# A change to a kernel

A Trainium2 kernel in Tile for eight cores. Each change is traced through the code before it is run; then its result is given, and at the end why.

## The inputs

From the reference program:

~~~python
kernel_name = 'mk_decoder_postln_d1_seqx_r4_7a6ce6'
~~~

The reference program's inputs, by name, type and shape, before any split over the cores:

~~~text
x: bfloat16 [4, 512, 256]
ctx_1024: bfloat16 [4, 512, 256]
L0_attn_Wq: bfloat16 [256, 256]
L0_attn_bq: bfloat16 [256]
L0_attn_Wk: bfloat16 [256, 256]
L0_attn_bk: bfloat16 [256]
L0_attn_Wv: bfloat16 [256, 256]
L0_attn_bv: bfloat16 [256]
L0_attn_Wo: bfloat16 [256, 256]
L0_attn_bo: bfloat16 [256]
L0_xattn_Wq: bfloat16 [256, 256]
L0_xattn_bq: bfloat16 [256]
L0_xattn_Wk: bfloat16 [256, 256]
L0_xattn_bk: bfloat16 [256]
L0_xattn_Wv: bfloat16 [256, 256]
L0_xattn_bv: bfloat16 [256]
L0_xattn_Wo: bfloat16 [256, 256]
L0_xattn_bo: bfloat16 [256]
L0_ffn_gate_w: bfloat16 [256, 8]
L0_ffn_gate_b: bfloat16 [8]
L0_ffn_w1: bfloat16 [8, 256, 1024]
L0_ffn_b1: bfloat16 [8, 1024]
L0_ffn_w2: bfloat16 [8, 1024, 256]
L0_ffn_b2: bfloat16 [8, 256]
L0_ffn_ws1: bfloat16 [256, 1024]
L0_ffn_bs1: bfloat16 [1024]
L0_ffn_ws2: bfloat16 [1024, 256]
L0_ffn_bs2: bfloat16 [256]
~~~

## The kernel

This version passes the check below.

~~~python
import ml_dtypes
import numpy as np
from contextlib import ExitStack
import concourse.bass as bass
from concourse import mybir
F32 = mybir.dt.float32
BF = mybir.dt.bfloat16
U32 = mybir.dt.uint32
AF = mybir.ActivationFunctionType
ALU = mybir.AluOpType
AX = mybir.AxisListType
PE = mybir.EngineType.PE
ACT = mybir.EngineType.Activation
NEG = -1e30
def input_shard_spec():
    return {
        "x": (("core_a", "core_b"), None, None),
        "ctx_1024": (("core_a", "core_b"), None, None),
    }
def _const_ident():
    return np.eye(128, dtype=np.float32).astype(ml_dtypes.bfloat16)
def _const_bf():
    k = np.arange(128)[:, None]
    q = np.arange(128)[None, :]
    utri = (k <= q).astype(np.float32)
    ones = np.ones((128, 128), np.float32)
    iota = np.tile(np.arange(1, 129, dtype=np.float32)[None, :], (128, 1))
    iota8 = np.tile(np.arange(8, dtype=np.float32)[None, :], (128, 1))
    return np.concatenate([utri, ones, iota, iota8], axis=1).astype(ml_dtypes.bfloat16)
def _const_mask():
    m = np.zeros((2, 128, 4, 256), np.float32)
    p = np.arange(128)
    for h in range(2):
        for t in range(2):
            qpos = ((3 - t) if h else t) * 128 + p
            for kb in range(4):
                kpos = kb * 128 + p
                m[h, :, kb, t * 128:(t + 1) * 128] = np.where(kpos[:, None] > qpos[None, :], NEG, 0.0)
    return m.reshape(2, 128, 1024).astype(ml_dtypes.bfloat16)
def _const_f32():
    p = np.arange(128)
    even = ((p // 16) % 2 == 0).astype(np.float32)
    return np.stack([even, 1.0 - even, np.full(128, 1e-5, np.float32), np.zeros(128, np.float32)], axis=1)
def kernel(tc, ins, outs):
    nc = tc.nc
    out = outs[0]
    V, S, T, G, P = nc.vector, nc.scalar, nc.tensor, nc.gpsimd, nc.sync
    id_d = nc.inline_tensor(_const_ident(), name="cident")
    cb_d = nc.inline_tensor(_const_bf(), name="cbf")
    cm_d = nc.inline_tensor(_const_mask(), name="cmask")
    cf_d = nc.inline_tensor(_const_f32(), name="cf32")
    with ExitStack() as es:
        sb = es.enter_context(tc.sbuf_pool(name="sb", bufs=1))
        wk = es.enter_context(tc.sbuf_pool(name="wk", bufs=2))
        es.enter_context(tc.manual_schedule(engines={PE, ACT}))
        pools = ExitStack()
        cur = {}
        def phase(name, n_big, n_sm):
            pools.close()
            cur["p"] = pools.enter_context(tc.psum_pool(name=name, bufs=1, reuse_waits="tile"))
            cur["n"] = (n_big, n_sm)
        def sm(name, dt=F32):
            return cur["p"].tile([128, 512 if dt is F32 else 1024], dt, name=name, tag="sm", bufs=cur["n"][1])
        def big(name):
            return cur["p"].tile([128, 2, 512], F32, name=name, tag="big", bufs=cur["n"][0])
        phase("psA", 0, 8)
        x = ins["x"]
        ctx = ins["ctx_1024"]
        def wview(key):
            return ins[key].rearrange("(c p) n -> p c n", p=128)
        def wtile(nm):
            return sb.tile([128, 2, 256], BF, name=nm)
        xs = sb.tile([128, 4, 256], BF, name="xs")
        P.dma_start(out=xs[:], in_=x[0, :, :].rearrange("(t p) n -> p t n", p=128))
        ident = sb.tile([128, 128], BF, name="ident")
        S.dma_start(out=ident[:], in_=id_d[:, :])
        wk1, wq1, wv1, wo1 = wtile("wk1"), wtile("wq1"), wtile("wv1"), wtile("wo1")
        S.dma_start(out=wk1[:], in_=wview("L0_attn_Wk"))
        S.dma_start(out=wq1[:], in_=wview("L0_attn_Wq"))
        S.preload_act_table_set("natural_log_exp_and_others")
        brow1 = sb.tile([6, 128], BF, name="brow1")
        for i, key in enumerate(("L0_attn_bk", "L0_attn_bq", "L0_attn_bv")):
            G.dma_start(out=brow1[2 * i:2 * i + 2, :], in_=ins[key].rearrange("(a b) -> a b", b=128))
        h_t = T.partition_id() % 2
        h_g = G.partition_id() % 2
        mask = sb.tile([128, 4, 256], BF, name="mask")
        G.dma_start(out=mask[:], in_=cm_d[bass.ds(h_g, 1), :, :].rearrange("a p (k n) -> (a p) k n", k=4))
        P.dma_start(out=wv1[:], in_=wview("L0_attn_Wv"))
        P.dma_start(out=wo1[:], in_=wview("L0_attn_Wo"))
        cb = sb.tile([128, 392], BF, name="cb")
        P.dma_start(out=cb[:], in_=cb_d[:, :])
        utri = cb[:, 0:128]
        ones = cb[:, 128:256]
        iota = cb[:, 256:384]
        iota8 = cb[:, 384:392]
        orow = sb.tile([1, 4 * 256 + 8], BF, name="orow")
        rows = ("L0_attn_bo", "L0_xattn_bv", "L0_xattn_bo", "L0_ffn_bs2")
        def orow_load(i):
            G.dma_start(out=orow[:, i * 256:(i + 1) * 256], in_=ins[rows[i]].rearrange("(a b) -> a b", a=1))
        orow_load(0)
        xo = sb.tile([128, 2, 256], BF, name="xo")
        for t in range(2):
            G.dma_start(out=xo[:, t, :], in_=x[0, bass.ds(h_g * ((3 - 2 * t) * 128) + t * 128, 128), :])
        cs = sb.tile([128, 4, 256], BF, name="cs")
        P.dma_start(out=cs[:], in_=ctx[0, :, :].rearrange("(t p) n -> p t n", p=128))
        xw = sb.tile([128, 4, 2, 256], BF, name="xw")
        for i, key in enumerate(("L0_xattn_Wk", "L0_xattn_Wv", "L0_xattn_Wq", "L0_xattn_Wo")):
            P.dma_start(out=xw[:, i], in_=wview(key))
        brow2 = sb.tile([76, 128], BF, name="brow2")
        cf = sb.tile([128, 4], F32, name="cf")
        G.dma_start(out=cf[:], in_=cf_d[:, :])
        r = 0
        brofs = {}
        for key, n in (("L0_xattn_bq", 2), ("L0_xattn_bk", 2), ("L0_ffn_bs1", 8)):
            G.dma_start(out=brow2[r:r + n, :], in_=ins[key].rearrange("(a b) -> a b", b=128))
            brofs[key] = r
            r += n
        G.dma_start(out=brow2[r:r + 64, :], in_=ins["L0_ffn_b1"].rearrange("e (a b) -> (e a) b", b=128))
        brofs["L0_ffn_b1"] = r
        nb2 = r + 64
        for i in range(1, 4):
            orow_load(i)
        G.dma_start(out=orow[:, 1024:1032], in_=ins["L0_ffn_gate_b"].rearrange("(a b) -> a b", a=1))
        gw = sb.tile([128, 2, 8], BF, name="gw")
        P.dma_start(out=gw[:], in_=wview("L0_ffn_gate_w"))
        b2 = sb.tile([8, 256], BF, name="b2")
        P.dma_start(out=b2[:], in_=ins["L0_ffn_b2"][:, :])
        ws1 = sb.tile([128, 2, 1024], BF, name="ws1")
        P.dma_start(out=ws1[:], in_=wview("L0_ffn_ws1"))
        ws2 = sb.tile([128, 8, 256], BF, name="ws2")
        P.dma_start(out=ws2[:], in_=ins["L0_ffn_ws2"].rearrange("(m p) n -> p m n", p=128))
        w1 = []
        w2 = []
        for e2 in range(4):
            a = sb.tile([128, 2, 2, 1024], BF, name=f"w1_{e2}")
            P.dma_start(out=a[:], in_=ins["L0_ffn_w1"][2 * e2:2 * e2 + 2].rearrange("e (c p) n -> p e c n", p=128))
            b = sb.tile([128, 2, 8, 256], BF, name=f"w2_{e2}")
            P.dma_start(out=b[:], in_=ins["L0_ffn_w2"][2 * e2:2 * e2 + 2].rearrange("e (m p) n -> p e m n", p=128))
            w1 += [a[:, 0], a[:, 1]]
            w2 += [b[:, 0], b[:, 1]]
        zz = sb.tile([128, 512], BF, name="zz")
        V.memset(zz[:], 0.0)
        def warm(n, w=512):
            pz = sm("pz")
            for _ in range(n):
                T.matmul(pz[:, 0:w], lhsT=zz[:, 0:128], rhs=zz[:, 0:w], start=True, stop=True, skip_group_check=True)
        warm(6)
        xT = sb.tile([128, 2, 512], BF, name="xT")
        for c in range(2):
            pt = sm("pt_x", BF)
            for t in range(4):
                T.transpose(pt[:, t * 128:(t + 1) * 128], xs[:, t, c * 128:(c + 1) * 128], ident[:])
            (S.copy if c else V.tensor_copy)(out=xT[:, c, :], in_=pt[:, 0:512])
        bcol1 = sb.tile([128, 6], F32, name="bcol1")
        pt = sm("pt_b1", BF)
        T.transpose(pt[:, 0:6], brow1[:, :], ident[0:6, 0:6])
        V.tensor_copy(out=bcol1[:], in_=pt[:, 0:6])
        KT = sb.tile([128, 2, 512], BF, name="KT")
        QT = sb.tile([128, 2, 256], BF, name="QT")
        VT = sb.tile([128, 2, 512], BF, name="VT")
        def proj512(w, dst, b0):
            for m in range(2):
                pk = sm("pk")
                for c in range(2):
                    T.matmul(pk[:], lhsT=w[:, c, m * 128:(m + 1) * 128], rhs=xT[:, c, :], start=c == 0, stop=c == 1)
                if m == 0:
                    V.tensor_scalar(out=dst[:, 0, :], in0=pk[:], scalar1=bcol1[:, b0:b0 + 1], scalar2=None, op0=ALU.add)
                else:
                    S.activation(out=dst[:, 1, :], in_=pk[:], func=AF.Identity, bias=bcol1[:, b0 + 1:b0 + 2])
        def blk(t):
            return h_t * ((3 - 2 * t) * 128) + t * 128
        proj512(wk1, KT, 0)
        for m in range(2):
            pq = sm("pq")
            for t in range(2):
                for c in range(2):
                    T.matmul(pq[:, t * 128:(t + 1) * 128], lhsT=wq1[:, c, m * 128:(m + 1) * 128],
                             rhs=xT[:, c, bass.ds(blk(t), 128)], start=c == 0, stop=c == 1)
            if m == 0:
                V.tensor_scalar(out=QT[:, 0, :], in0=pq[:, 0:256], scalar1=bcol1[:, 2:3], scalar2=None, op0=ALU.add)
            else:
                S.activation(out=QT[:, 1, :], in_=pq[:, 0:256], func=AF.Identity, bias=bcol1[:, 3:4])
        PT = sb.tile([128, 4, 256], BF, name="PT")
        for kb in range(4):
            if kb % 2 == 0:
                sc = sm("sc")
            o = sc[:, (kb % 2) * 256:(kb % 2) * 256 + 256]
            for m in range(2):
                T.matmul(o, lhsT=KT[:, m, kb * 128:(kb + 1) * 128], rhs=QT[:, m, :], start=m == 0, stop=False)
            T.matmul(o, lhsT=ident[:], rhs=mask[:, kb, :], start=False, stop=True)
            if kb % 2:
                S.activation(out=PT[:, kb - 1:kb + 1, :].rearrange("p k n -> p (k n)"), in_=sc[:], func=AF.Exp,
                             scale=1.0 / 16)
        proj512(wv1, VT, 4)
        VE = sb.tile([128, 4, 257], BF, name="VE")
        G.memset(VE[:, :, 256:257], 1.0)
        for t in range(4):
            if t % 2 == 0:
                pv = sm("pv2")
            o = pv[:, (t % 2) * 256:(t % 2) * 256 + 256]
            for m in range(2):
                T.matmul(o, lhsT=VT[:, m, t * 128:(t + 1) * 128], rhs=wo1[:, m, :], start=m == 0, stop=False)
            T.matmul(o, lhsT=ones[0:1, :], rhs=orow[:, 0:256], start=False, stop=True)
            if t % 2:
                (S.copy if t == 3 else V.tensor_copy)(out=VE[:, t - 1:t + 1, 0:256],
                                                      in_=pv[:].rearrange("p (t n) -> p t n", t=2))
        def ln_stats(xin, pfx):
            st = wk.tile([128, 6], F32, name="st", tag=f"st{pfx}")
            V.bn_stats(out=st[:], in_=xin)
            mv = wk.tile([128, 2], F32, name="mv", tag=f"mv{pfx}")
            V.bn_aggr(out=mv[:], in_=st[:])
            ln = wk.tile([128, 1], F32, name="ln", tag=f"ln{pfx}")
            S.activation(out=ln[:], in_=mv[:, 1:2], func=AF.Ln, bias=cf[:, 2:3])
            rs = wk.tile([128, 1], F32, name="rs", tag=f"rs{pfx}")
            S.activation(out=rs[:], in_=ln[:], func=AF.Exp, scale=-0.5)
            return mv, rs
        def ln_apply(eng, o, xin, mv, rs):
            eng.tensor_scalar(out=o, in0=xin, scalar1=mv[:, 0:1], scalar2=rs[:], op0=ALU.subtract, op1=ALU.mult)
        x1f = sb.tile([128, 2, 256], F32, name="x1f")
        x1b = sb.tile([128, 2, 256], BF, name="x1b")
        lself = sb.tile([128, 2], F32, name="lself")
        def self_pv(q):
            po = sm("po")
            for k in range(4):
                T.matmul(po[:, 0:257], lhsT=PT[:, k, q * 128:(q + 1) * 128], rhs=VE[:, k, :], start=k == 0, stop=k == 3)
            ri = wk.tile([128, 1], F32, name="ri")
            V.reciprocal(out=ri[:], in_=po[:, 256:257])
            xp = wk.tile([128, 256], F32, name="xp")
            V.scalar_tensor_tensor(out=xp[:], in0=po[:, 0:256], scalar=ri[:], in1=xo[:, q, :], op0=ALU.mult, op1=ALU.add)
            mv, rs = ln_stats(xp[:], "a")
            ln_apply(V, x1b[:, q, :], xp[:], mv, rs)
            ln_apply(G, x1f[:, q, :], xp[:], mv, rs)
        cT = sb.tile([128, 2, 384], BF, name="cT")
        xwT = sb.tile([128, 4, 2, 256], BF, name="xwT")
        K2 = [sb.tile([128, 2, 384], BF, name=f"K2_{par}") for par in range(2)]
        V2 = sb.tile([128, 3, 16, 17], BF, name="V2")
        bcol = sb.tile([128, nb2], F32, name="bcol")
        G.memset(V2[:, :, :, 16:17], 1.0)
        def bc(key, i):
            o = brofs[key] + i
            return bcol[:, o:o + 1]
        def xw_transpose(i):
            pt = sm("pt_w", BF)
            for ec in range(2):
                for fc in range(2):
                    o = ec * 256 + fc * 128
                    T.transpose(pt[:, o:o + 128], xw[:, i, fc, ec * 128:(ec + 1) * 128], ident[:])
            (V.tensor_copy if i % 2 else S.copy)(out=xwT[:, i].rearrange("p c n -> p (c n)"), in_=pt[:, 0:512])
        for c in range(2):
            pt = sm("pt_c", BF)
            for t in range(3):
                T.transpose(pt[:, t * 128:(t + 1) * 128],
                            cs[:].rearrange("p t n -> p (t n)")[:, bass.ds(2 * blk(t) + c * 128, 128)], ident[:])
            (S.copy if c else V.tensor_copy)(out=cT[:, c, :], in_=pt[:, 0:384])
        xw_transpose(0)
        xw_transpose(1)
        self_pv(0)
        self_pv(1)
        pt = sm("pt_b", BF)
        T.transpose(pt[:, 0:nb2], brow2[:, :], ident[0:nb2, 0:nb2])
        V.tensor_copy(out=bcol[:], in_=pt[:, 0:nb2])
        for m in range(2):
            pk = sm("pk2")
            for c in range(2):
                T.matmul(pk[:, 0:384], lhsT=xwT[:, 0, c, m * 128:(m + 1) * 128], rhs=cT[:, c, :], start=c == 0, stop=c == 1)
            for par in range(2):
                V.tensor_scalar(out=K2[par][:, m, :], in0=pk[:, 0:384], scalar1=bc("L0_xattn_bk", m),
                                scalar2=cf[:, par:par + 1], op0=ALU.add, op1=ALU.mult)
        xw_transpose(2)
        for t in range(3):
            if t % 2 == 0:
                pv = sm("pv3")
            o = pv[:, (t % 2) * 256:(t % 2) * 256 + 256]
            for c in range(2):
                T.matmul(o, lhsT=cT[:, c, t * 128:(t + 1) * 128], rhs=xwT[:, 1, c, :], start=c == 0, stop=False)
            T.matmul(o, lhsT=ones[0:1, :], rhs=orow[:, 256:512], start=False, stop=True)
            if t == 1:
                S.copy(out=V2[:, 0:2, :, 0:16], in_=pv[:].rearrange("p (t h d) -> p t h d", d=16, t=2))
        S.copy(out=V2[:, 2, :, 0:16], in_=pv[:, 0:256].rearrange("p (h d) -> p h d", d=16))
        def transpose256(src, name):
            dst = sb.tile([128, 2, 256], BF, name=name)
            for t in range(2):
                pt = sm("pt_" + name, BF)
                for c in range(2):
                    T.transpose(pt[:, c * 128:(c + 1) * 128], src[:, t, c * 128:(c + 1) * 128], ident[:])
                V.tensor_copy(out=dst[:, :, t * 128:(t + 1) * 128], in_=pt[:, 0:256].rearrange("p (c n) -> p c n", c=2))
            return dst
        x1T = transpose256(x1b, "x1T")
        Q2 = sb.tile([128, 2, 256], BF, name="Q2")
        for m in range(2):
            pq = sm("pq2")
            for c in range(2):
                T.matmul(pq[:, 0:256], lhsT=xwT[:, 2, c, m * 128:(m + 1) * 128], rhs=x1T[:, c, :], start=c == 0, stop=c == 1)
            if m == 0:
                V.tensor_scalar(out=Q2[:, m, :], in0=pq[:, 0:256], scalar1=bc("L0_xattn_bq", m), scalar2=None, op0=ALU.add)
            else:
                S.activation(out=Q2[:, m, :], in_=pq[:, 0:256], func=AF.Identity, bias=bc("L0_xattn_bq", m))
        xw_transpose(3)
        phase("psB", 2, 4)
        units = []
        for c in range(2):
            units += [("own", c, par, gp) for par in range(2) for gp in range(2)] + [("nbr", c, 0, gp) for gp in range(2)]
        pps = {}
        AC = {}
        def scores(u):
            kind, c, par, gp = units[u]
            s2 = big("sc2")
            if kind == "own":
                for gi in range(2):
                    g = gp * 2 + gi
                    rows = slice(32 * g, 32 * g + 32)
                    for kb in range(2):
                        T.matmul(s2[:, gi, kb * 256:(kb + 1) * 256], lhsT=K2[par][rows, c, kb * 128:(kb + 1) * 128],
                                 rhs=Q2[rows, c, :], start=True, stop=True, tile_position=(32 * g, 0))
                pp = wk.tile([128, 2, 2, 256], BF, name="pp", tag="pp", bufs=4)
                S.activation(out=pp[:].rearrange("p a b n -> p a (b n)"), in_=s2[:], func=AF.Exp, scale=0.25)
            else:
                for gi in range(2):
                    g = gp * 2 + gi
                    rows = slice(32 * g, 32 * g + 32)
                    for pa in range(2):
                        T.matmul(s2[:, gi, pa * 128:(pa + 1) * 128], lhsT=K2[pa][rows, c, 256:384],
                                 rhs=Q2[rows, c, 128:256], start=True, stop=True, tile_position=(32 * g, 0))
                pp = wk.tile([128, 2, 2, 128], BF, name="pn", tag="pn", bufs=3)
                S.activation(out=pp[:].rearrange("p a b n -> p a (b n)"), in_=s2[:, :, 0:256], func=AF.Exp, scale=0.25)
            pps[u] = pp
        def pv_unit(u):
            kind, c, par, gp = units[u]
            pp = pps[u]
            if (c, 0) not in AC:
                for q in range(2):
                    AC[c, q] = [sm("AC")[:, 0:272].rearrange("p (a h d) -> p a h d", a=2, h=8), True]
            def mm(q, a, hh, lhsT, kb, last):
                t = AC[c, q]
                T.matmul(t[0][:, a, hh, :], lhsT=lhsT, rhs=V2[:, kb, c * 8 + hh, :], start=t[1], stop=last, skip_group_check=True)
                t[1] = False
            if kind == "own":
                for q in range(2):
                    for gi in range(2):
                        hh = (gp * 2 + gi) * 2 + par
                        for kb in range(2):
                            w = pp[:, gi, kb, q * 128:(q + 1) * 128]
                            if kb == q:
                                mm(q, 0, hh, w, kb, True)
                            mm(q, 1, hh, w, kb, kb == 1 and q == 0)
            else:
                for gi in range(2):
                    for pa in range(2):
                        mm(1, 1, (gp * 2 + gi) * 2 + pa, pp[:, gi, pa, :], 2, True)
        tO = sb.tile([128, 2, 2, 2, 128], BF, name="tO")
        lx = sb.tile([128, 4, 2, 8], F32, name="lx")
        def combine(c, q):
            t = AC[c, q][0]
            rr = wk.tile([128, 2, 8], F32, name="rr")
            V.reciprocal(out=rr[:], in_=t[:, :, :, 16])
            V.tensor_tensor(out=tO[:, q, c].rearrange("p a (h d) -> p a h d", d=16), in0=t[:, :, :, 0:16],
                            in1=rr[:].unsqueeze(3).to_broadcast([128, 2, 8, 16]), op=ALU.mult)
        for u in range(2):
            scores(u)
        for u in range(len(units)):
            kind, c, par, gp = units[u]
            if u + 2 < len(units):
                scores(u + 2)
            pv_unit(u)
            if kind == "own" and (par, gp) == (1, 1):
                combine(c, 0)
            if kind == "nbr" and gp == 1:
                combine(c, 1)
        x2f = sb.tile([128, 2, 256], F32, name="x2f")
        x2b = sb.tile([128, 2, 256], BF, name="x2b")
        OT = sb.tile([128, 2, 2, 128], BF, name="OT")
        for q in range(2):
            pt = sm("pt_o")
            for c in range(2):
                for a in range(2):
                    T.matmul(pt[:, c * 128:(c + 1) * 128], lhsT=tO[:, q, c, a, :], rhs=ident[:], start=a == 0, stop=a == 1)
            V.tensor_copy(out=OT[:, q].rearrange("p c n -> p (c n)"), in_=pt[:, 0:256])
            po = sm("po2")[:, 0:256]
            for c in range(2):
                T.matmul(po, lhsT=OT[:, q, c, :], rhs=xwT[:, 3, c, :], start=c == 0, stop=False)
            T.matmul(po, lhsT=ones[0:1, :], rhs=orow[:, 512:768], start=False, stop=True)
            xp = wk.tile([128, 256], F32, name="xp2")
            V.tensor_tensor(out=xp[:], in0=po, in1=x1f[:, q, :], op=ALU.add)
            mv, rs = ln_stats(xp[:], "b")
            ln_apply(V, x2b[:, q, :], xp[:], mv, rs)
            ln_apply(G, x2f[:, q, :], xp[:], mv, rs)
        S.preload_act_table_set("gelu_and_others")
        phase("psC", 0, 6)
        x2T = transpose256(x2b, "x2T")
        pg = sm("pg")
        for t in range(2):
            o = pg[:, t * 8:(t + 1) * 8]
            for c in range(2):
                T.matmul(o, lhsT=x2T[:, c, t * 128:(t + 1) * 128], rhs=gw[:, c, :], start=c == 0, stop=False)
            T.matmul(o, lhsT=ones[0:1, :], rhs=orow[:, 1024:1032], start=False, stop=True)
        lg = sb.tile([128, 2, 8], F32, name="lg")
        V.tensor_copy(out=lg[:].rearrange("p t e -> p (t e)"), in_=pg[:, 0:16])
        mx = sb.tile([128, 2, 8], F32, name="mx")
        ix = sb.tile([128, 2, 8], U32, name="ix")
        for t in range(2):
            V.max(out=mx[:, t, :], in_=lg[:, t, :])
            V.max_index(out=ix[:, t, :], in_max=mx[:, t, :], in_values=lg[:, t, :])
        ixf = sb.tile([128, 2, 2], F32, name="ixf")
        V.tensor_copy(out=ixf[:], in_=ix[:, :, 0:2])
        oh = sb.tile([128, 2, 2, 8], F32, name="oh")
        for t in range(2):
            V.tensor_tensor(out=oh[:, t], in0=iota8.unsqueeze(1).to_broadcast([128, 2, 8]),
                            in1=ixf[:, t, :].unsqueeze(2).to_broadcast([128, 2, 8]), op=ALU.is_equal)
        Mb = sb.tile([128, 2, 8], BF, name="Mb")
        V.tensor_tensor(out=Mb[:], in0=oh[:, :, 0, :], in1=oh[:, :, 1, :], op=ALU.add)
        df = sb.tile([128, 2], F32, name="df")
        G.tensor_tensor(out=df[:], in0=mx[:, :, 0], in1=mx[:, :, 1], op=ALU.subtract)
        th = sb.tile([128, 2], F32, name="th")
        S.activation(out=th[:], in_=df[:], func=AF.Tanh, scale=0.5)
        wt = sb.tile([128, 2, 2], F32, name="wt")
        G.tensor_scalar(out=wt[:, :, 0], in0=th[:], scalar1=0.5, scalar2=0.5, op0=ALU.mult, op1=ALU.add)
        G.tensor_scalar(out=wt[:, :, 1], in0=th[:], scalar1=-0.5, scalar2=0.5, op0=ALU.mult, op1=ALU.add)
        ohw = sb.tile([128, 2, 2, 8], F32, name="ohw")
        for t in range(2):
            G.tensor_tensor(out=ohw[:, t], in0=oh[:, t], in1=wt[:, t, :].unsqueeze(2).to_broadcast([128, 2, 8]), op=ALU.mult)
        Cf = sb.tile([128, 2, 8], F32, name="Cf")
        G.tensor_tensor(out=Cf[:], in0=ohw[:, :, 0, :], in1=ohw[:, :, 1, :], op=ALU.add)
        Cb = sb.tile([128, 2, 8], BF, name="Cb")
        G.tensor_copy(out=Cb[:], in_=Cf[:])
        yac = cur["p"].tile([128, 512], F32, name="yac")
        ptb = cur["p"].tile([128, 512], F32, name="ptb")
        yacc = [yac[:, t * 256:(t + 1) * 256] for t in range(2)]
        hs = sb.tile([128, 8, 256], BF, name="hs")
        def shared1(half):
            for bk in range(2):
                ph = sm("phs")
                for mi in range(2):
                    m = 4 * half + 2 * bk + mi
                    for c in range(2):
                        T.matmul(ph[:, mi * 256:(mi + 1) * 256], lhsT=ws1[:, c, m * 128:(m + 1) * 128], rhs=x2T[:, c, :],
                                 start=c == 0, stop=c == 1)
                for mi in range(2):
                    m = 4 * half + 2 * bk + mi
                    S.activation(out=hs[:, m, :], in_=ph[:, mi * 256:(mi + 1) * 256], func=AF.Gelu,
                                 bias=bc("L0_ffn_bs1", m))
        shared1(0)
        shared1(1)
        pp_ = sm("ppos")
        T.matmul(pp_[:, 0:16], lhsT=utri, rhs=Mb[:].rearrange("p t e -> p (t e)"), start=True, stop=False)
        T.matmul(pp_[:, 8:16], lhsT=ones, rhs=Mb[:, 0, :], start=False, stop=True)
        vpos = sb.tile([128, 16], F32, name="vpos")
        V.tensor_tensor(out=vpos[:], in0=pp_[:, 0:16], in1=Mb[:].rearrange("p t e -> p (t e)"), op=ALU.mult)
        Pe = sb.tile([128, 8, 2, 128], BF, name="Pe")
        PeW = sb.tile([128, 8, 2, 128], BF, name="PeW")
        for e in range(8):
            for t in range(2):
                V.tensor_scalar(out=Pe[:, e, t, :], in0=iota, scalar1=vpos[:, t * 8 + e:t * 8 + e + 1], scalar2=None,
                                op0=ALU.is_equal)
                G.tensor_scalar(out=PeW[:, e, t, :], in0=iota, scalar1=vpos[:, t * 8 + e:t * 8 + e + 1],
                                scalar2=Cf[:, t, e:e + 1], op0=ALU.is_equal, op1=ALU.mult)
        for t in range(2):
            for m in range(8):
                T.matmul(yacc[t], lhsT=hs[:, m, t * 128:(t + 1) * 128], rhs=ws2[:, m, :], start=(m == 0 and t == 0), stop=False,
                         skip_group_check=True)
            T.matmul(yacc[t], lhsT=ones[0:1, :], rhs=orow[:, 768:1024], start=False, stop=False, skip_group_check=True)
        CT = sb.tile([8, 2, 128], BF, name="CT")
        XT, hT, PTe, Y = {}, {}, {}, {}
        def dispatch(e):
            pgx = sm("pgx")
            for c in range(2):
                for t in range(2):
                    T.matmul(pgx[:, c * 128:(c + 1) * 128], lhsT=x2b[:, t, c * 128:(c + 1) * 128], rhs=Pe[:, e, t, :],
                             start=t == 0, stop=t == 1)
            XT[e] = wk.tile([128, 2, 128], BF, name="XT", tag="XT", bufs=2)
            V.tensor_copy(out=XT[e][:].rearrange("p c n -> p (c n)"), in_=pgx[:, 0:256])
        def slots_t(e):
            o = ptb[:, (e % 2) * 256:(e % 2) * 256 + 256]
            for t in range(2):
                T.matmul(o[:, t * 128:(t + 1) * 128], lhsT=PeW[:, e, t, :], rhs=ident[:], start=True, stop=True)
            PTe[e] = wk.tile([128, 256], BF, name="PTe", tag="PTe", bufs=3)
            V.tensor_copy(out=PTe[e][:], in_=o)
        def first(e):
            hT[e] = wk.tile([128, 8, 128], BF, name="hT", tag="hT", bufs=2)
            for bk in range(2):
                phe = sm("phe")
                for mi in range(4):
                    m = 4 * bk + mi
                    for c in range(2):
                        T.matmul(phe[:, mi * 128:(mi + 1) * 128], lhsT=w1[e][:, c, m * 128:(m + 1) * 128], rhs=XT[e][:, c, :],
                                 start=c == 0, stop=c == 1)
                for mi in range(4):
                    m = 4 * bk + mi
                    S.activation(out=hT[e][:, m, :], in_=phe[:, mi * 128:(mi + 1) * 128], func=AF.Gelu,
                                 bias=bc("L0_ffn_b1", e * 8 + m))
        def second(e):
            py = sm("py")
            for m in range(8):
                T.matmul(py[:, 0:256], lhsT=hT[e][:, m, :], rhs=w2[e][:, m, :], start=m == 0, stop=m == 7)
            Y[e] = wk.tile([128, 256], BF, name="Y", tag="Y", bufs=2)
            V.tensor_copy(out=Y[e][:], in_=py[:, 0:256])
        def scatter(e):
            for t in range(2):
                T.matmul(yacc[t], lhsT=PTe[e][:, t * 128:(t + 1) * 128], rhs=Y[e][:], start=False, stop=e == 7,
                         skip_group_check=True)
        dispatch(0)
        for e in range(8):
            first(e)
            if e == 0:
                for t in range(2):
                    pc = sm("pcT", BF)
                    T.transpose(pc[0:8, 0:128], Cb[:, t, :], ident[:])
                    V.tensor_copy(out=CT[:, t, :], in_=pc[0:8, 0:128])
            if e + 1 < 8:
                dispatch(e + 1)
            slots_t(e)
            if e == 0:
                for t in range(2):
                    T.matmul(yacc[t], lhsT=CT[:, t, :], rhs=b2[:], start=False, stop=False, skip_group_check=True)
            if e >= 2:
                scatter(e - 2)
            if e >= 1:
                second(e - 1)
        S.preload_act_table_set("natural_log_exp_and_others")
        second(7)
        scatter(6)
        scatter(7)
        mine = sb.tile([128, 2, 256], BF, name="mine")
        every = sb.tile([128, 8, 512], BF, name="every")
        for t in range(2):
            xp = wk.tile([128, 256], F32, name="xp3")
            V.tensor_tensor(out=xp[:], in0=yacc[t], in1=x2f[:, t, :], op=ALU.add)
            mv, rs = ln_stats(xp[:], "c")
            ln_apply(V, mine[:, t, :], xp[:], mv, rs)
        with tc.collective(replica_groups=[list(range(8))], shared_outs=[every[:]], sems=1) as cc:
            (recv,) = cc.sems
            cc.remote_dma_broadcast_einops(every[:], mine[:].rearrange("p t n -> p (t n)"), remote_sem=recv,
                                           repeat="R p f -> S p R f")
            cc.wait_inc(recv, 16, acquire=[every[:]])
        ev = every[:].rearrange("p r (t n) -> p r t n", t=2)
        for b in range(4):
            P.dma_start(out=out[b, 0:256, :].rearrange("(t p) n -> p t n", p=128), in_=ev[:, 2 * b])
            S.dma_start(out=out[b, 384:512, :], in_=ev[:, 2 * b + 1, 0])
            S.dma_start(out=out[b, 256:384, :], in_=ev[:, 2 * b + 1, 1])
        pools.close()
~~~

## The check

Each version is built for the chip and then run in the instruction-level simulator with its race detector on. The run must end, and the outputs must be finite and agree with the reference within bounds. A version can fail by a data race, a semaphore race, a deadlock, NaN or inf, wrong values, a read of memory that it has not written, or a refusal by the build. The simulator fills memory that was never written with NaN and refuses most reads of bytes that still belong to an earlier tile. Tile gives a tile its slot at its first write; tiles of one tag take their slots in the order in which the code first writes them, while other ready work may be reordered; a deadlock over slots is found when the kernel is built.

## Change 1, to the kernel above

~~~diff
--- before.py
+++ after.py
@@ -26,7 +26,8 @@
     ones = np.ones((128, 128), np.float32)
     iota = np.tile(np.arange(1, 129, dtype=np.float32)[None, :], (128, 1))
     iota8 = np.tile(np.arange(8, dtype=np.float32)[None, :], (128, 1))
-    return np.concatenate([utri, ones, iota, iota8], axis=1).astype(ml_dtypes.bfloat16)
+    even = ((np.arange(128) // 16) % 2 == 0).astype(np.float32)[:, None]
+    return np.concatenate([utri, ones, iota, iota8, even, 1.0 - even], axis=1).astype(ml_dtypes.bfloat16)
 def _const_mask():
     m = np.zeros((2, 128, 4, 256), np.float32)
     p = np.arange(128)
@@ -37,10 +38,6 @@
                 kpos = kb * 128 + p
                 m[h, :, kb, t * 128:(t + 1) * 128] = np.where(kpos[:, None] > qpos[None, :], NEG, 0.0)
     return m.reshape(2, 128, 1024).astype(ml_dtypes.bfloat16)
-def _const_f32():
-    p = np.arange(128)
-    even = ((p // 16) % 2 == 0).astype(np.float32)
-    return np.stack([even, 1.0 - even, np.full(128, 1e-5, np.float32), np.zeros(128, np.float32)], axis=1)
 def kernel(tc, ins, outs):
     nc = tc.nc
     out = outs[0]
@@ -48,7 +45,6 @@
     id_d = nc.inline_tensor(_const_ident(), name="cident")
     cb_d = nc.inline_tensor(_const_bf(), name="cbf")
     cm_d = nc.inline_tensor(_const_mask(), name="cmask")
-    cf_d = nc.inline_tensor(_const_f32(), name="cf32")
     with ExitStack() as es:
         sb = es.enter_context(tc.sbuf_pool(name="sb", bufs=1))
         wk = es.enter_context(tc.sbuf_pool(name="wk", bufs=2))
@@ -70,6 +66,13 @@
             return ins[key].rearrange("(c p) n -> p c n", p=128)
         def wtile(nm):
             return sb.tile([128, 2, 256], BF, name=nm)
+        zz = sb.tile([128, 512], BF, name="zz")
+        V.memset(zz[:], 0.0)
+        def warm(n, w=512):
+            pz = sm("pz")
+            for _ in range(n):
+                T.matmul(pz[:, 0:w], lhsT=zz[:, 0:128], rhs=zz[:, 0:w], start=True, stop=True, skip_group_check=True)
+        warm(5)
         xs = sb.tile([128, 4, 256], BF, name="xs")
         P.dma_start(out=xs[:], in_=x[0, :, :].rearrange("(t p) n -> p t n", p=128))
         ident = sb.tile([128, 128], BF, name="ident")
@@ -87,64 +90,65 @@
         G.dma_start(out=mask[:], in_=cm_d[bass.ds(h_g, 1), :, :].rearrange("a p (k n) -> (a p) k n", k=4))
         P.dma_start(out=wv1[:], in_=wview("L0_attn_Wv"))
         P.dma_start(out=wo1[:], in_=wview("L0_attn_Wo"))
-        cb = sb.tile([128, 392], BF, name="cb")
+        cs = sb.tile([128, 4, 256], BF, name="cs")
+        P.dma_start(out=cs[:], in_=ctx[0, :, :].rearrange("(t p) n -> p t n", p=128))
+        cb = sb.tile([128, 394], BF, name="cb")
         P.dma_start(out=cb[:], in_=cb_d[:, :])
         utri = cb[:, 0:128]
         ones = cb[:, 128:256]
         iota = cb[:, 256:384]
         iota8 = cb[:, 384:392]
-        orow = sb.tile([1, 4 * 256 + 8], BF, name="orow")
-        rows = ("L0_attn_bo", "L0_xattn_bv", "L0_xattn_bo", "L0_ffn_bs2")
-        def orow_load(i):
-            G.dma_start(out=orow[:, i * 256:(i + 1) * 256], in_=ins[rows[i]].rearrange("(a b) -> a b", a=1))
-        orow_load(0)
         xo = sb.tile([128, 2, 256], BF, name="xo")
         for t in range(2):
             G.dma_start(out=xo[:, t, :], in_=x[0, bass.ds(h_g * ((3 - 2 * t) * 128) + t * 128, 128), :])
-        cs = sb.tile([128, 4, 256], BF, name="cs")
-        P.dma_start(out=cs[:], in_=ctx[0, :, :].rearrange("(t p) n -> p t n", p=128))
+        bo_b = sb.tile([128, 256], BF, name="bo_b")
+        G.dma_start(out=bo_b[:], in_=ins["L0_attn_bo"].rearrange("(a n) -> a n", a=1).to_broadcast([128, 256]))
         xw = sb.tile([128, 4, 2, 256], BF, name="xw")
         for i, key in enumerate(("L0_xattn_Wk", "L0_xattn_Wv", "L0_xattn_Wq", "L0_xattn_Wo")):
             P.dma_start(out=xw[:, i], in_=wview(key))
         brow2 = sb.tile([76, 128], BF, name="brow2")
-        cf = sb.tile([128, 4], F32, name="cf")
-        G.dma_start(out=cf[:], in_=cf_d[:, :])
         r = 0
         brofs = {}
-        for key, n in (("L0_xattn_bq", 2), ("L0_xattn_bk", 2), ("L0_ffn_bs1", 8)):
+        for key, n in (("L0_xattn_bk", 2), ("L0_xattn_bq", 2), ("L0_ffn_bs1", 8)):
             G.dma_start(out=brow2[r:r + n, :], in_=ins[key].rearrange("(a b) -> a b", b=128))
             brofs[key] = r
             r += n
         G.dma_start(out=brow2[r:r + 64, :], in_=ins["L0_ffn_b1"].rearrange("e (a b) -> (e a) b", b=128))
         brofs["L0_ffn_b1"] = r
         nb2 = r + 64
-        for i in range(1, 4):
-            orow_load(i)
-        G.dma_start(out=orow[:, 1024:1032], in_=ins["L0_ffn_gate_b"].rearrange("(a b) -> a b", a=1))
+        orow = sb.tile([1, 3 * 256 + 8], BF, name="orow")
+        for i, key in enumerate(("L0_xattn_bv", "L0_xattn_bo", "L0_ffn_bs2")):
+            G.dma_start(out=orow[:, i * 256:(i + 1) * 256], in_=ins[key].rearrange("(a b) -> a b", a=1))
+        G.dma_start(out=orow[:, 768:776], in_=ins["L0_ffn_gate_b"].rearrange("(a b) -> a b", a=1))
         gw = sb.tile([128, 2, 8], BF, name="gw")
         P.dma_start(out=gw[:], in_=wview("L0_ffn_gate_w"))
         b2 = sb.tile([8, 256], BF, name="b2")
         P.dma_start(out=b2[:], in_=ins["L0_ffn_b2"][:, :])
         ws1 = sb.tile([128, 2, 1024], BF, name="ws1")
-        P.dma_start(out=ws1[:], in_=wview("L0_ffn_ws1"))
         ws2 = sb.tile([128, 8, 256], BF, name="ws2")
-        P.dma_start(out=ws2[:], in_=ins["L0_ffn_ws2"].rearrange("(m p) n -> p m n", p=128))
         w1 = []
         w2 = []
-        for e2 in range(4):
-            a = sb.tile([128, 2, 2, 1024], BF, name=f"w1_{e2}")
-            P.dma_start(out=a[:], in_=ins["L0_ffn_w1"][2 * e2:2 * e2 + 2].rearrange("e (c p) n -> p e c n", p=128))
-            b = sb.tile([128, 2, 8, 256], BF, name=f"w2_{e2}")
-            P.dma_start(out=b[:], in_=ins["L0_ffn_w2"][2 * e2:2 * e2 + 2].rearrange("e (m p) n -> p e m n", p=128))
-            w1 += [a[:, 0], a[:, 1]]
-            w2 += [b[:, 0], b[:, 1]]
-        zz = sb.tile([128, 512], BF, name="zz")
-        V.memset(zz[:], 0.0)
-        def warm(n, w=512):
-            pz = sm("pz")
-            for _ in range(n):
-                T.matmul(pz[:, 0:w], lhsT=zz[:, 0:128], rhs=zz[:, 0:w], start=True, stop=True, skip_group_check=True)
-        warm(6)
+        def moe_weight_loads(after):
+            V.tensor_copy(out=ws1[0:1, 0, 0:1], in_=after)
+            P.dma_start(out=ws1[:], in_=wview("L0_ffn_ws1"))
+            P.dma_start(out=ws2[:], in_=ins["L0_ffn_ws2"].rearrange("(m p) n -> p m n", p=128))
+            for e2 in range(4):
+                a = sb.tile([128, 2, 2, 1024], BF, name=f"w1_{e2}")
+                P.dma_start(out=a[:], in_=ins["L0_ffn_w1"][2 * e2:2 * e2 + 2].rearrange("e (c p) n -> p e c n", p=128))
+                b = sb.tile([128, 2, 8, 256], BF, name=f"w2_{e2}")
+                P.dma_start(out=b[:], in_=ins["L0_ffn_w2"][2 * e2:2 * e2 + 2].rearrange("e (m p) n -> p e m n", p=128))
+                w1.extend([a[:, 0], a[:, 1]])
+                w2.extend([b[:, 0], b[:, 1]])
+        eps = sb.tile([128, 1], F32, name="eps")
+        V.memset(eps[:], 1e-5)
+        VE = sb.tile([128, 4, 257], BF, name="VE")
+        V.memset(VE[:, :, 256:257], 1.0)
+        V2 = sb.tile([128, 3, 16, 17], BF, name="V2")
+        V.memset(V2[:, :, :, 16:17], 1.0)
+        eo = sb.tile([128, 2], F32, name="eo")
+        V.tensor_copy(out=eo[:], in_=cb[:, 392:394])
+        xob = sb.tile([128, 2, 256], F32, name="xob")
+        G.tensor_tensor(out=xob[:], in0=xo[:], in1=bo_b[:].unsqueeze(1).to_broadcast([128, 2, 256]), op=ALU.add)
         xT = sb.tile([128, 2, 512], BF, name="xT")
         for c in range(2):
             pt = sm("pt_x", BF)
@@ -191,32 +195,62 @@
             if kb % 2:
                 S.activation(out=PT[:, kb - 1:kb + 1, :].rearrange("p k n -> p (k n)"), in_=sc[:], func=AF.Exp,
                              scale=1.0 / 16)
+        cT = sb.tile([128, 2, 384], BF, name="cT")
+        xwT = sb.tile([128, 4, 2, 256], BF, name="xwT")
+        K2f = sb.tile([128, 2, 384], BF, name="K2f")
+        K2 = [sb.tile([128, 2, 384], BF, name=f"K2_{par}") for par in range(2)]
+        bcol = sb.tile([128, nb2], F32, name="bcol")
+        def bc(key, i):
+            o = brofs[key] + i
+            return bcol[:, o:o + 1]
+        def xw_transpose(i, eng):
+            pt = sm("pt_w", BF)
+            for ec in range(2):
+                for fc in range(2):
+                    o = ec * 256 + fc * 128
+                    T.transpose(pt[:, o:o + 128], xw[:, i, fc, ec * 128:(ec + 1) * 128], ident[:])
+            (V.tensor_copy if eng is V else S.copy)(out=xwT[:, i].rearrange("p c n -> p (c n)"), in_=pt[:, 0:512])
         proj512(wv1, VT, 4)
-        VE = sb.tile([128, 4, 257], BF, name="VE")
-        G.memset(VE[:, :, 256:257], 1.0)
+        for c in range(2):
+            pt = sm("pt_c", BF)
+            for t in range(3):
+                T.transpose(pt[:, t * 128:(t + 1) * 128],
+                            cs[:].rearrange("p t n -> p (t n)")[:, bass.ds(2 * blk(t) + c * 128, 128)], ident[:])
+            V.tensor_copy(out=cT[:, c, :], in_=pt[:, 0:384])
+        xw_transpose(0, V)
         for t in range(4):
             if t % 2 == 0:
                 pv = sm("pv2")
             o = pv[:, (t % 2) * 256:(t % 2) * 256 + 256]
             for m in range(2):
-                T.matmul(o, lhsT=VT[:, m, t * 128:(t + 1) * 128], rhs=wo1[:, m, :], start=m == 0, stop=False)
-            T.matmul(o, lhsT=ones[0:1, :], rhs=orow[:, 0:256], start=False, stop=True)
+                T.matmul(o, lhsT=VT[:, m, t * 128:(t + 1) * 128], rhs=wo1[:, m, :], start=m == 0, stop=m == 1)
             if t % 2:
                 (S.copy if t == 3 else V.tensor_copy)(out=VE[:, t - 1:t + 1, 0:256],
                                                       in_=pv[:].rearrange("p (t n) -> p t n", t=2))
+        pt = sm("pt_b", BF)
+        T.transpose(pt[:, 0:nb2], brow2[:, :], ident[0:nb2, 0:nb2])
+        V.tensor_copy(out=bcol[:], in_=pt[:, 0:nb2])
+        for m in range(2):
+            pk = sm("pk2")
+            for c in range(2):
+                T.matmul(pk[:, 0:384], lhsT=xwT[:, 0, c, m * 128:(m + 1) * 128], rhs=cT[:, c, :], start=c == 0, stop=c == 1)
+            S.activation(out=K2f[:, m, :], in_=pk[:, 0:384], func=AF.Identity, bias=bc("L0_xattn_bk", m))
+            for par in range(2):
+                G.tensor_scalar(out=K2[par][:, m, :], in0=K2f[:, m, :], scalar1=eo[:, par:par + 1], scalar2=None, op0=ALU.mult)
         def ln_stats(xin, pfx):
             st = wk.tile([128, 6], F32, name="st", tag=f"st{pfx}")
             V.bn_stats(out=st[:], in_=xin)
             mv = wk.tile([128, 2], F32, name="mv", tag=f"mv{pfx}")
             V.bn_aggr(out=mv[:], in_=st[:])
             ln = wk.tile([128, 1], F32, name="ln", tag=f"ln{pfx}")
-            S.activation(out=ln[:], in_=mv[:, 1:2], func=AF.Ln, bias=cf[:, 2:3])
+            S.activation(out=ln[:], in_=mv[:, 1:2], func=AF.Ln, bias=eps[:])
             rs = wk.tile([128, 1], F32, name="rs", tag=f"rs{pfx}")
             S.activation(out=rs[:], in_=ln[:], func=AF.Exp, scale=-0.5)
             return mv, rs
         def ln_apply(eng, o, xin, mv, rs):
             eng.tensor_scalar(out=o, in0=xin, scalar1=mv[:, 0:1], scalar2=rs[:], op0=ALU.subtract, op1=ALU.mult)
         x1f = sb.tile([128, 2, 256], F32, name="x1f")
+        x1l = sb.tile([128, 2, 256], BF, name="x1l")
         x1b = sb.tile([128, 2, 256], BF, name="x1b")
         lself = sb.tile([128, 2], F32, name="lself")
         def self_pv(q):
@@ -226,57 +260,16 @@
             ri = wk.tile([128, 1], F32, name="ri")
             V.reciprocal(out=ri[:], in_=po[:, 256:257])
             xp = wk.tile([128, 256], F32, name="xp")
-            V.scalar_tensor_tensor(out=xp[:], in0=po[:, 0:256], scalar=ri[:], in1=xo[:, q, :], op0=ALU.mult, op1=ALU.add)
+            V.scalar_tensor_tensor(out=xp[:], in0=po[:, 0:256], scalar=ri[:], in1=xob[:, q, :], op0=ALU.mult, op1=ALU.add)
             mv, rs = ln_stats(xp[:], "a")
             ln_apply(V, x1b[:, q, :], xp[:], mv, rs)
             ln_apply(G, x1f[:, q, :], xp[:], mv, rs)
-        cT = sb.tile([128, 2, 384], BF, name="cT")
-        xwT = sb.tile([128, 4, 2, 256], BF, name="xwT")
-        K2 = [sb.tile([128, 2, 384], BF, name=f"K2_{par}") for par in range(2)]
-        V2 = sb.tile([128, 3, 16, 17], BF, name="V2")
-        bcol = sb.tile([128, nb2], F32, name="bcol")
-        G.memset(V2[:, :, :, 16:17], 1.0)
-        def bc(key, i):
-            o = brofs[key] + i
-            return bcol[:, o:o + 1]
-        def xw_transpose(i):
-            pt = sm("pt_w", BF)
-            for ec in range(2):
-                for fc in range(2):
-                    o = ec * 256 + fc * 128
-                    T.transpose(pt[:, o:o + 128], xw[:, i, fc, ec * 128:(ec + 1) * 128], ident[:])
-            (V.tensor_copy if i % 2 else S.copy)(out=xwT[:, i].rearrange("p c n -> p (c n)"), in_=pt[:, 0:512])
-        for c in range(2):
-            pt = sm("pt_c", BF)
-            for t in range(3):
-                T.transpose(pt[:, t * 128:(t + 1) * 128],
-                            cs[:].rearrange("p t n -> p (t n)")[:, bass.ds(2 * blk(t) + c * 128, 128)], ident[:])
-            (S.copy if c else V.tensor_copy)(out=cT[:, c, :], in_=pt[:, 0:384])
-        xw_transpose(0)
-        xw_transpose(1)
+            G.tensor_tensor(out=x1l[:, q, :], in0=x1f[:, q, :], in1=x1b[:, q, :], op=ALU.subtract)
         self_pv(0)
         self_pv(1)
-        pt = sm("pt_b", BF)
-        T.transpose(pt[:, 0:nb2], brow2[:, :], ident[0:nb2, 0:nb2])
-        V.tensor_copy(out=bcol[:], in_=pt[:, 0:nb2])
-        for m in range(2):
-            pk = sm("pk2")
-            for c in range(2):
-                T.matmul(pk[:, 0:384], lhsT=xwT[:, 0, c, m * 128:(m + 1) * 128], rhs=cT[:, c, :], start=c == 0, stop=c == 1)
-            for par in range(2):
-                V.tensor_scalar(out=K2[par][:, m, :], in0=pk[:, 0:384], scalar1=bc("L0_xattn_bk", m),
-                                scalar2=cf[:, par:par + 1], op0=ALU.add, op1=ALU.mult)
-        xw_transpose(2)
-        for t in range(3):
-            if t % 2 == 0:
-                pv = sm("pv3")
-            o = pv[:, (t % 2) * 256:(t % 2) * 256 + 256]
-            for c in range(2):
-                T.matmul(o, lhsT=cT[:, c, t * 128:(t + 1) * 128], rhs=xwT[:, 1, c, :], start=c == 0, stop=False)
-            T.matmul(o, lhsT=ones[0:1, :], rhs=orow[:, 256:512], start=False, stop=True)
-            if t == 1:
-                S.copy(out=V2[:, 0:2, :, 0:16], in_=pv[:].rearrange("p (t h d) -> p t h d", d=16, t=2))
-        S.copy(out=V2[:, 2, :, 0:16], in_=pv[:, 0:256].rearrange("p (h d) -> p h d", d=16))
+        xw_transpose(2, S)
+        xw_transpose(1, S)
+        moe_weight_loads(bcol[0:1, 0:1])
         def transpose256(src, name):
             dst = sb.tile([128, 2, 256], BF, name=name)
             for t in range(2):
@@ -295,8 +288,18 @@
                 V.tensor_scalar(out=Q2[:, m, :], in0=pq[:, 0:256], scalar1=bc("L0_xattn_bq", m), scalar2=None, op0=ALU.add)
             else:
                 S.activation(out=Q2[:, m, :], in_=pq[:, 0:256], func=AF.Identity, bias=bc("L0_xattn_bq", m))
-        xw_transpose(3)
-        phase("psB", 2, 4)
+        for t in range(3):
+            if t % 2 == 0:
+                pv = sm("pv3")
+            o = pv[:, (t % 2) * 256:(t % 2) * 256 + 256]
+            for c in range(2):
+                T.matmul(o, lhsT=cT[:, c, t * 128:(t + 1) * 128], rhs=xwT[:, 1, c, :], start=c == 0, stop=False)
+            T.matmul(o, lhsT=ones[0:1, :], rhs=orow[:, 0:256], start=False, stop=True)
+            if t == 1:
+                V.tensor_copy(out=V2[:, 0:2, :, 0:16], in_=pv[:].rearrange("p (t h d) -> p t h d", d=16, t=2))
+        V.tensor_copy(out=V2[:, 2, :, 0:16], in_=pv[:, 0:256].rearrange("p (h d) -> p h d", d=16))
+        xw_transpose(3, V)
+        phase("psB", 2, 2)
         units = []
         for c in range(2):
             units += [("own", c, par, gp) for par in range(2) for gp in range(2)] + [("nbr", c, 0, gp) for gp in range(2)]
@@ -355,6 +358,21 @@
             V.reciprocal(out=rr[:], in_=t[:, :, :, 16])
             V.tensor_tensor(out=tO[:, q, c].rearrange("p a (h d) -> p a h d", d=16), in0=t[:, :, :, 0:16],
                             in1=rr[:].unsqueeze(3).to_broadcast([128, 2, 8, 16]), op=ALU.mult)
+        OT = sb.tile([128, 2, 2, 128], BF, name="OT")
+        po2 = []
+        def out_transpose(c, q, eng):
+            pt = big("pt_o")[:, 0, :]
+            for a in range(2):
+                T.matmul(pt[:, 0:128], lhsT=tO[:, q, c, a, :], rhs=ident[:], start=a == 0, stop=a == 1)
+            (S.copy if eng is S else V.tensor_copy)(out=OT[:, q, c, :], in_=pt[:, 0:128])
+        def out_start():
+            for q in range(2):
+                po2.append(cur["p"].tile([128, 256], F32, name="po2", tag=f"po2_{q}", bufs=1))
+                T.matmul(po2[q][:], lhsT=ident[:], rhs=x1b[:, q, :], start=True, stop=False)
+                T.matmul(po2[q][:], lhsT=ident[:], rhs=x1l[:, q, :], start=False, stop=False)
+                T.matmul(po2[q][:], lhsT=ones[0:1, :], rhs=orow[:, 256:512], start=False, stop=False)
+        def out_proj(c, q):
+            T.matmul(po2[q][:], lhsT=OT[:, q, c, :], rhs=xwT[:, 3, c, :], start=False, stop=c == 1)
         for u in range(2):
             scores(u)
         for u in range(len(units)):
@@ -366,24 +384,24 @@
                 combine(c, 0)
             if kind == "nbr" and gp == 1:
                 combine(c, 1)
+            if u == 10:
+                out_start()
+                for q in range(2):
+                    out_transpose(0, q, V)
+            if u == 11:
+                for q in range(2):
+                    out_proj(0, q)
         x2f = sb.tile([128, 2, 256], F32, name="x2f")
+        x2l = sb.tile([128, 2, 256], BF, name="x2l")
         x2b = sb.tile([128, 2, 256], BF, name="x2b")
-        OT = sb.tile([128, 2, 2, 128], BF, name="OT")
         for q in range(2):
-            pt = sm("pt_o")
-            for c in range(2):
-                for a in range(2):
-                    T.matmul(pt[:, c * 128:(c + 1) * 128], lhsT=tO[:, q, c, a, :], rhs=ident[:], start=a == 0, stop=a == 1)
-            V.tensor_copy(out=OT[:, q].rearrange("p c n -> p (c n)"), in_=pt[:, 0:256])
-            po = sm("po2")[:, 0:256]
-            for c in range(2):
-                T.matmul(po, lhsT=OT[:, q, c, :], rhs=xwT[:, 3, c, :], start=c == 0, stop=False)
-            T.matmul(po, lhsT=ones[0:1, :], rhs=orow[:, 512:768], start=False, stop=True)
-            xp = wk.tile([128, 256], F32, name="xp2")
-            V.tensor_tensor(out=xp[:], in0=po, in1=x1f[:, q, :], op=ALU.add)
+            out_transpose(1, q, S)
+            out_proj(1, q)
+            xp = po2[q]
             mv, rs = ln_stats(xp[:], "b")
             ln_apply(V, x2b[:, q, :], xp[:], mv, rs)
-            ln_apply(G, x2f[:, q, :], xp[:], mv, rs)
+            ln_apply(V, x2f[:, q, :], xp[:], mv, rs)
+            G.tensor_tensor(out=x2l[:, q, :], in0=x2f[:, q, :], in1=x2b[:, q, :], op=ALU.subtract)
         S.preload_act_table_set("gelu_and_others")
         phase("psC", 0, 6)
         x2T = transpose256(x2b, "x2T")
@@ -392,7 +410,7 @@
             o = pg[:, t * 8:(t + 1) * 8]
             for c in range(2):
                 T.matmul(o, lhsT=x2T[:, c, t * 128:(t + 1) * 128], rhs=gw[:, c, :], start=c == 0, stop=False)
-            T.matmul(o, lhsT=ones[0:1, :], rhs=orow[:, 1024:1032], start=False, stop=True)
+            T.matmul(o, lhsT=ones[0:1, :], rhs=orow[:, 768:776], start=False, stop=True)
         lg = sb.tile([128, 2, 8], F32, name="lg")
         V.tensor_copy(out=lg[:].rearrange("p t e -> p (t e)"), in_=pg[:, 0:16])
         mx = sb.tile([128, 2, 8], F32, name="mx")
@@ -457,7 +475,9 @@
             for m in range(8):
                 T.matmul(yacc[t], lhsT=hs[:, m, t * 128:(t + 1) * 128], rhs=ws2[:, m, :], start=(m == 0 and t == 0), stop=False,
                          skip_group_check=True)
-            T.matmul(yacc[t], lhsT=ones[0:1, :], rhs=orow[:, 768:1024], start=False, stop=False, skip_group_check=True)
+            T.matmul(yacc[t], lhsT=ones[0:1, :], rhs=orow[:, 512:768], start=False, stop=False, skip_group_check=True)
+            for xr in (x2b, x2l):
+                T.matmul(yacc[t], lhsT=ident[:], rhs=xr[:, t, :], start=False, stop=False, skip_group_check=True)
         CT = sb.tile([8, 2, 128], BF, name="CT")
         XT, hT, PTe, Y = {}, {}, {}, {}
         def dispatch(e):
@@ -522,10 +542,8 @@
         mine = sb.tile([128, 2, 256], BF, name="mine")
         every = sb.tile([128, 8, 512], BF, name="every")
         for t in range(2):
-            xp = wk.tile([128, 256], F32, name="xp3")
-            V.tensor_tensor(out=xp[:], in0=yacc[t], in1=x2f[:, t, :], op=ALU.add)
-            mv, rs = ln_stats(xp[:], "c")
-            ln_apply(V, mine[:, t, :], xp[:], mv, rs)
+            mv, rs = ln_stats(yacc[t], "c")
+            ln_apply(V, mine[:, t, :], yacc[t], mv, rs)
         with tc.collective(replica_groups=[list(range(8))], shared_outs=[every[:]], sems=1) as cc:
             (recv,) = cc.sems
             cc.remote_dma_broadcast_einops(every[:], mine[:].rearrange("p t n -> p (t n)"), remote_sem=recv,
~~~

### Trace

1. The hunks, in order.
- `_const_bf` gains two columns; `_const_f32` and `cf` go away.
- `zz` and `warm(5)` move up and use psA tag `sm`.
- The `cs` load moves up. `cb` becomes 394 wide. `orow` shrinks to 776. `bo_b`, `eps`, `eo` and `xob` are new. `brow2` rows are reordered.
- The `ws1`, `ws2`, `w1` and `w2` loads move into `moe_weight_loads`.
- The cross-attention K work moves before `self_pv`, through a new `K2f`; the V2 work moves after `Q2`.
- `x1l` and `x2l` are residual low parts.
- psB goes from `2, 4` to `2, 2`, plus tags `po2_0` and `po2_1`. The output projection is split, with `pt_o` on tag `big`.
- Both last layer norms read PSUM directly, and `yacc` gains identity matmuls.

2. Constants. The widths are 128+128+128+8+1+1 = 394, matching `cb = sb.tile([128, 394]`. `even` sits at 392 and `1.0 - even` at 393; `eo` copies `cb[:, 392:394]` to F32. So par 0 gets even, as `cf[:, 0]` did. `cf[:, 2:3]` held 1e-5 and is now `eps`, filled by `V.memset(eps[:], 1e-5)`. No `cf` name remains in the new text.

3. Are the `orow` offsets consistent? The loop stores bv at 0:256, bo at 256:512, bs2 at 512:768; gate is at 768:776. Readers: pv3 uses 0:256, `out_start` uses 256:512, `yacc` uses 512:768, the gate uses 768:776. All four agree.
`brow2` has bk at 0, bq at 2, bs1 at 4, b1 at 12, `nb2` = 76; `bc` looks through `brofs`, so the swap changes nothing.

4. The self-attention bias. Before, bo was added to every row of VE, and a softmax average carries a constant through. Now the VE group ends with `stop=m == 1`, and `xob` = xo + bo enters `scalar_tensor_tensor` as `in1`. The algebra is equal, and `xob` is F32. `bo_b` is filled by a GpSimd DMA with a repeated DRAM source; the Trainium skill's DMA page says a source may repeat. Source and tile have the dtypes the old `orow` load had. GpSimd's add touches SBUF only.

5. `warm(5)` runs after `phase("psA", 0, 8)`, and `zz` is written by the memset above it. The `pz` tile has no reader, so its last matmul frees it.

6. `moe_weight_loads(bcol[0:1, 0:1])`: could the one-element copy survive in `ws1`? The copy writes `ws1[0:1, 0, 0:1]`, and `P.dma_start(out=ws1[:]` covers the same byte, so Tile records a write-after-write and the DMA comes second. The source is [1,1], already written by the `pt_b` copy. `w1` and `w2` are extended in order e = 0..7 before `first(0)`.

7. K2. PE order: VT, cT transposes, xwT[0], VE, `pt_b`, `pk2`. `bcol` is written before `S.activation(out=K2f...bias=bc(...))`. GpSimd multiplies SBUF `K2f` by 0 or 1, so rounding to bf16 first gives the same value. GpSimd cannot reach PSUM, and the detour through `K2f` respects that.
xwT uses: 0 for K, 2 for Q2 (made before), 1 for pv3 (made before), 3 for `out_proj` (made before psB). `eng is V` compares the same local object.

8. psA slots. Does PE, fixed in program order with ACT, block on a slot whose reader comes later? -style check on the slots: every tile that is read (`pt_x`, `pt_b1`, `pk`, `pq`, `sc`, `pt_c`, `pt_w`, `pv2`, `pt_b`, `pk2`, `po`, `pt_x1T`, `pq2`, `pv3`) has its reader written before the next tile eight places on. Executing in code order is therefore always possible, and no cycle closes.

9. psB space. `big` is [128,2,512] F32 = 4096 B = 2 banks; two of them take 4. `sm` takes 2; `po2_0` and `po2_1` take 1 each. The total is 8 of 8 banks.

10. AC with two `sm` slots. pv_unit(0) takes both for c=0. c=0 covers units 0..5; combine(0,0) is at u=3 and combine(0,1) at u=5. c=1 takes its pair in pv_unit(6), after both releases in code order. scores(6) and scores(7), issued at u=4 and u=5, use `big`, not `sm`. No wait points forward.

11. `big` near the end. scores(11) is issued at u=9; at u=10, `u + 2 < 12` fails. Units 10 and 11 hold both slots. After pv_unit(10), `out_start` writes `po2` and then `out_transpose(0, 0, V)` needs unit 10's slot, freed by its Exp, already ahead in ACT order. `out_transpose(0, 1)` needs unit 11's Exp, likewise queued. At u=11, pv_unit(11) and combine(1,1) precede `out_proj(0, q)`. `out_transpose(1, q, S)` takes slots freed by the VectorE copies. ACT's copy for q=0 then meets Ln and Exp for q=0, whose inputs come from `out_proj(1, 0)`, already issued on PE. That closes the cycle question.
`pp` with four buffers sees three units alive, as before.

12. Does another group's start clear the `po2` partial sum? Each `po2[q]` has a bank of its own, and AC and `pt_o` lie in others. The sequence for q: x1b with start, x1l, bias, c=0, then c=1 with stop. All have extent [128,256]. The read follows the stop.

13. The value in `po2`. x1l = x1f − x1b rounded to bf16, so x1b + x1l recovers x1f to about 2^-16 relative; identity products are exact in F32. x1l is written on GpSimd from SBUF operands and PE's read depends on it. The transposed attention for c and q lands in `OT[:, q, c, :]`, 128 wide, as before.

14. `xp = po2[q]` feeds `bn_stats` and two `ln_apply(V, ...)`: one PSUM tensor input, SBUF pointer scalars, VectorE. The GpSimd form was dropped for x2f, so no GpSimd PSUM operand arises. x2l reads SBUF x2f and x2b.

15. `yacc`. Only m=0, t=0 starts; t=1 finds clear bits on its columns and overwrites. The added `ident` matmuls have `start=False` and follow ws2's first write in each half, so they add. The residual previously added from x2f now enters once, and the old `tensor_tensor` is gone: no double count.

16. Could VectorE read `yacc[0]` while PE writes `yacc[1]` in the same bank? PE's scatter(7) for t=1 is issued ahead of the reads in program order, and two engines on one bank of one tensor are serialised by Tile. For t=1, PE is finished.

17. V2's copies on VectorE: output dims t, h, d with steps 272, 17, 1 and matching contiguous PSUM input; column 16 is set by `V.memset`, a disjoint column. SBUF growth is about 6 KiB of new tiles against 4 KiB of removed `xp2` and `xp3` buffers. That is small.

18. Weighing. No fault was met. The riskiest new access is the long-lived `po2` pair beside `big` and `sm` in a full PSUM; `phase("psB", 2, 2)` with `tag=f"po2_{q}", bufs=1` closes it at exactly eight banks, and combine(0,1) at u=5 frees AC in time. The forecast is that this version passes, with some residual doubt about builder checks not visible here.

Verdict before the run: it passes the check (chance of passing: 85 in 100).

### Result

The version passed the check.

## Why change 1 passed

A near version deadlocked:

~~~text
concourse.bass_interp.DeadlockException: Deadlock detected!
Tile pt_o_577 (needed by I-578, InstMatmult from kernel.py::366) is waiting for a slot of tag 'sm' of pool 'psB' (bufs=2); all of that tag's slots are held by AC_536, AC_537.
If the tiles on a line above must be live at the same time, raise bufs= for their tag or give some of them another tag.
Core 0, ins I-579, InstMatmult from kernel.py::366 deadlocked waiting for instruction I-578, InstMatmult from kernel.py::366 to start in instruction I-579
Core 0, ins I-580, InstTensorCopy from kernel.py::367 deadlocked waiting for instruction I-579, InstMatmult from kernel.py::366 to complete in instruction I-580
[cut]
~~~

From that version to this one:

~~~diff
--- before.py
+++ after.py
@@ -362,5 +362,5 @@
         po2 = []
         def out_transpose(c, q, eng):
-            pt = sm("pt_o")
+            pt = big("pt_o")[:, 0, :]
             for a in range(2):
                 T.matmul(pt[:, 0:128], lhsT=tO[:, q, c, a, :], rhs=ident[:], start=a == 0, stop=a == 1)
@@ -385,9 +385,9 @@
             if kind == "nbr" and gp == 1:
                 combine(c, 1)
-            if u == 7:
+            if u == 10:
                 out_start()
                 for q in range(2):
                     out_transpose(0, q, V)
-            if u == 8:
+            if u == 11:
                 for q in range(2):
                     out_proj(0, q)
~~~

The tightest place is psB, whose eight banks are all taken: two `big` slots of two banks, two `sm` slots, `po2_0` and `po2_1`. From `pv_unit(6)` the c=1 accumulators AC hold both `sm` slots. They are released only by `combine(1, 0)` at u=9 and `combine(1, 1)` at u=11.

The near version took `pt = sm("pt_o")` at `if u == 7:`. PE is in `manual_schedule`, so the matmuls of `pv_unit(8)` and later, which must finish AC, stand behind that transpose. Its message says so: `pt_o_577` waits for a slot of tag `sm`, all held by `AC_536, AC_537`. The rule comes from the message and the code: a tile cannot get a slot whose holder is released only by work queued behind it.

Here `pt = big("pt_o")[:, 0, :]` asks for a `big` slot. At u=10 the slots belong to scores of units 10 and 11, already written, and their Exp reads precede the later copies on ACT, so both come free without any later PE work. The move to `if u == 10:` also places the transposes after `combine(1, 0)`. Which of the two edits suffices alone was not run; by the code, either likely removes this wait.

On a chip. No chip run of this version is shown, and a pass in the simulator leaves that open.

The trace in hindsight. The forecast was right. Step 11 decided it: it follows `pt_o` onto the `big` slots of units 10 and 11 and finds the Exp reads already queued. Steps 9 and 10 supply the bank sum, 4 + 2 + 1 + 1 = 8, and the AC lifetimes. Step 18 cites `combine(0,1)` at u=5, which frees the c=0 pair; the near version hung on the c=1 pair, which step 11's use of `big` keeps out of the way. The pass settles the doubt about builder checks for this version in the simulator. No step rested on left-out lines.

To carry over. When temporary PSUM tiles are moved into a loop on a manually ordered engine, check for each tile that a slot of its tag is free or has a holder that can be released by work written before it. Long-lived accumulators sharing that tag are the first holders to list.
